# Rescheduling of the weight, mask and first-row loads, and of the weight-maximum and weight-scaling chain, to later trips of the x-load loop

A Trainium2 kernel in raw Bass, reviewed for correctness before it was run.

## The reference

~~~python
import numpy as np
import jax
import jax.numpy as jnp
def _softmax(x, axis=-1):
    return jax.nn.softmax(x, axis=axis)
def _gelu(x):
    return jax.nn.gelu(x, approximate=True)
def _silu(x):
    return jax.nn.silu(x)
def _sigmoid(x):
    return jax.nn.sigmoid(x)
def _layernorm(x, axis=-1, eps=1e-05):
    m = jnp.mean(x, axis=axis, keepdims=True)
    v = jnp.var(x, axis=axis, keepdims=True)
    return (x - m) / jnp.sqrt(v + eps)
def _scatter_add(tgt, idx, src, axis=0):
    return tgt.at[idx].add(src)
def _segment_sum(src, seg, n):
    return jax.ops.segment_sum(src, seg, n)
kernel_name = 'mk_conv_preact_d1_conv_nhwc384_r2_e948ff'
def setup_inputs(seed: int=0):
    np.random.seed(seed)
    _w = jnp.asarray
    def _rec_inputs():
        import jax
        import jax.numpy as jnp
        _gk = jax.random.key(seed)
        x = -9.26e-05 + 0.9999 * jax.random.normal(jax.random.fold_in(_gk, 1), (1, 128, 192, 192), jnp.float32)
        return x
    x = _rec_inputs()
    def _L0_conv_setup():
        import jax, jax.numpy as jnp
        import numpy as np
        N_HEAD = 12
        SCALING = 0.17677669529663687
        key = jax.random.key(seed)
        ks = jax.random.split(key, 6)
        B, R, C, E = (1, 128, 192, 192)
        s = 1.0 / np.sqrt(E)
        return {'x': jax.random.normal(ks[0], (B, R, C, E), dtype=jnp.float32), 'Wq': jax.random.normal(ks[1], (E, E), dtype=jnp.float32) * s, 'Wk': jax.random.normal(ks[2], (E, E), dtype=jnp.float32) * s, 'Wv': jax.random.normal(ks[3], (E, E), dtype=jnp.float32) * s, 'Wq_s': jax.random.normal(ks[4], (E, E), dtype=jnp.float32) * s, 'Wk_s': jax.random.normal(ks[5], (E, E), dtype=jnp.float32) * s, 'res_mask': jnp.ones((B, C), dtype=jnp.int32), 'seq_mask': jnp.ones((B, R), dtype=jnp.int32)}
    _L0_conv_all = _L0_conv_setup()
    _L0_conv_in = {k: v for k, v in _L0_conv_all.items() if k in ('Wq', 'Wk', 'Wv', 'Wq_s', 'Wk_s', 'res_mask', 'seq_mask')}
    del _L0_conv_all
    return {'x': x, 'L0_conv_Wq': _L0_conv_in['Wq'], 'L0_conv_Wk': _L0_conv_in['Wk'], 'L0_conv_Wv': _L0_conv_in['Wv'], 'L0_conv_Wq_s': _L0_conv_in['Wq_s'], 'L0_conv_Wk_s': _L0_conv_in['Wk_s'], 'L0_conv_res_mask': _L0_conv_in['res_mask'], 'L0_conv_seq_mask': _L0_conv_in['seq_mask']}
def reference(x, L0_conv_Wq, L0_conv_Wk, L0_conv_Wv, L0_conv_Wq_s, L0_conv_Wk_s, L0_conv_res_mask, L0_conv_seq_mask):
    import jax
    import jax.numpy as jnp
    def _L0_conv_ref(x, Wq, Wk, Wv, Wq_s, Wk_s, res_mask, seq_mask):
        import jax, jax.numpy as jnp
        import numpy as np
        N_HEAD = 12
        SCALING = 0.17677669529663687
        B, R, C, E = x.shape
        H = N_HEAD
        D = E // H
        NEG = jnp.finfo(x.dtype).min
        scale_s = 1.0 / np.sqrt(D)
        msa = jnp.transpose(x, (0, 2, 1, 3))
        q0 = msa[:, :, 0]
        Qs = (q0 @ Wq_s).reshape(B, C, 1, H, D)
        Qs = jnp.transpose(Qs, (0, 1, 3, 2, 4)) * scale_s
        Ks = (msa @ Wk_s).reshape(B, C, R, H, D)
        Ks = jnp.transpose(Ks, (0, 1, 3, 4, 2))
        QKs = Qs @ Ks
        QKs = jnp.where(seq_mask[:, None, None, None, :] == 0, NEG, QKs)
        sw = jax.nn.softmax(QKs, axis=-1)
        sw = jnp.transpose(sw, (0, 4, 1, 2, 3))
        scaling = SCALING / np.sqrt(C)
        Q = (x @ Wq).reshape(B, R, C, H, D) * scaling * sw
        K = (x @ Wk).reshape(B, R, C, H, D)
        V = (x @ Wv).reshape(B, R, C, H, D)
        QK = jnp.einsum('brihd,brjhd->bhij', Q, K)
        rm = res_mask[:, :, None] * res_mask[:, None, :]
        QK = jnp.where(rm[:, None, :, :] == 0, NEG, QK)
        attn = jax.nn.softmax(QK, axis=-1)
        out = jnp.einsum('bhij,brjhd->brihd', attn, V)
        return out.reshape(B, R, C, E)
    def _gn(v, G=32, eps=1e-05):
        B_, H_, W_, C_ = v.shape
        g = v.reshape(B_, H_, W_, G, C_ // G)
        m = jnp.mean(g, axis=(1, 2, 4), keepdims=True)
        s = jnp.var(g, axis=(1, 2, 4), keepdims=True)
        return ((g - m) / jnp.sqrt(s + eps)).reshape(v.shape)
    def _ln_c(v, eps=1e-06):
        m = jnp.mean(v, axis=-1, keepdims=True)
        s = jnp.var(v, axis=-1, keepdims=True)
        return (v - m) / jnp.sqrt(s + eps)
    def _ln_t(v, eps=1e-05):
        m = jnp.mean(v, axis=-1, keepdims=True)
        s = jnp.var(v, axis=-1, keepdims=True)
        return (v - m) / jnp.sqrt(s + eps)
    def _to_tokens(v):
        B_, H_, W_, C_ = v.shape
        return v.reshape(B_, H_ * W_, C_)
    def _from_tokens(t, like):
        return t.reshape(like.shape)
    x = x + _L0_conv_ref(_gn(x), L0_conv_Wq, L0_conv_Wk, L0_conv_Wv, L0_conv_Wq_s, L0_conv_Wk_s, L0_conv_res_mask, L0_conv_seq_mask)
    return x
_drawn_inputs = setup_inputs
def setup_inputs(seed=0):
    import zlib
    import numpy as np
    out = dict(_drawn_inputs(seed))
    spreads = {}
    factors = {'L0_conv_Wq': 8.0, 'L0_conv_Wk': 8.0, 'L0_conv_Wq_s': 8.0, 'L0_conv_Wk_s': 8.0}
    for name, (base, spread) in spreads.items():
        noise = np.random.default_rng([zlib.crc32(name.encode()), seed]).standard_normal(out[name].shape)
        drawn = base * np.exp(spread * noise) if base else spread * noise
        out[name] = jnp.asarray(drawn.astype(out[name].dtype))
    for name, factor in factors.items():
        out[name] = (out[name] * factor).astype(out[name].dtype)
    return out
~~~

## The kernel before

This version passed the check below.

Parts that the change does not touch are left out, as marked.

~~~python
import concourse.bass as bass
from concourse import mybir
from contextlib import ExitStack
fp32 = mybir.dt.float32
fp16 = mybir.dt.float16
bf16 = mybir.dt.bfloat16
int32 = mybir.dt.int32
ALU = mybir.AluOpType
ACT = mybir.ActivationFunctionType
AX = mybir.AxisListType
R, C, E, H = 128, 192, 192, 12
D = E // H
G, GC = 32, E // 32
P = 128
E1 = E - P
HALF = H // 2
EH = HALF * D
FMAX = 3.4028234663852886e38
EPS = 1e-5
U_SCALE = 0.125
SW_SCALE = 2.0
CI = 8
NQ = CI // 2
NCH = C // CI
CHUNK = CI * E
NSLOT = 6
CW = (2 * EH + E, 2 * EH)
RI = 16
NRC = R // RI
NV = HALF
CB = 16
NB_HI = C // CB
UG = 3
UJ = C // 2 // UG
WQ, WK, WV, WQS, WKS = range(5)
def row_column_attention(nc, x, wq, wk, wv, wqs, wks, res_mask, seq_mask, out):
# ... lines 37 to 42 left out
    xt_dram = nc.dram_tensor("xt_scratch", [NCH, P, 3 * NQ * 2 * R], fp16, kind="Internal").ap()
    v0_dram = nc.dram_tensor("v0_scratch", [2, P, R, 2 * EH], fp16, kind="Internal").ap()
    v1_dram = nc.dram_tensor("v1_scratch", [2, 2, E1, R, EH], fp16, kind="Internal").ap()
    ctx = ExitStack()
    with ctx:
        def sb(name, shape, dt=fp32):
            return ctx.enter_context(nc.sbuf_tensor(name, shape, dt))
        def sem(name):
            return ctx.enter_context(nc.semaphore(name))
        BIG = sb("BIG", [P, C * E])
        HEADW = 2 * C * D
        AREA = HEADW // 4
        QK = BIG[:, :].bitcast(fp16).rearrange("p (k w n) -> p k w n", k=HALF, w=2)
        QA = QK[:, :, 0, :].rearrange("p k (n d) -> p k n d", d=D)
        KA = QK[:, :, 1, :].rearrange("p k (b d c) -> p k b d c", d=D, c=CB)
        RAW = BIG[:, :].rearrange("p (a n) -> p a n", n=AREA)
# ... lines 59 to 62 left out
        XW = RI * EH * 3 // 2
        EIGHTHS = BIG[:, :].rearrange("p (k w n) -> p k w n", k=HALF, w=8)
        HALVES = BIG[:, :].bitcast(fp16).rearrange("p (k w n) -> p k w n", k=HALF, w=8)
# ... lines 66 to 69 left out
        EXTRA = sb("EXTRA", [P, 15104])
# ... lines 71 to 79 left out
        SCL = part(C // 2)
        SCO = part(C // 2)
        EXPO = part(P)
        ring = place[0]
        TT = [part(CHUNK).bitcast(fp16) for _ in range(4)]
        at_vs = place[0]
        VS = [part(CHUNK).bitcast(fp16).rearrange("p (i h s e) -> p i h s e", h=2, s=2, e=EH) for _ in range(2)]
        row_at = place[0]
        row_i = part(C).bitcast(int32)
        XR = [EXTRA[:, ring + k * CHUNK:ring + (k + 1) * CHUNK] for k in range(NSLOT)]
        place[0] = 0
        WS = part(4 * E).rearrange("p (w t n) -> p w t n", w=2, t=2)
        QX = part(2 * E).rearrange("p (t n) -> p t n", t=2)
        GM = part(9 * P // 2).bitcast(bf16).rearrange("p (a b n) -> p a b n", a=3, b=3)
        place[0] = at_tq
        ST = part(3 * NCH * 6).rearrange("p (t c s) -> p t c s", t=3, c=NCH)
        DM = part(3 * 2 * NCH).rearrange("p (t k) -> p t k", t=3)
        DM2 = part(3 * 2 * NCH).rearrange("p (t k) -> p t k", t=3)
        MT = EXTRA[:, ring - 256:ring]
        M01 = EXTRA[:, 0:2 * C].rearrange("p (t n) -> p t n", t=2)
        NEG = EXTRA[:, 2 * C:4 * C].rearrange("p (t n) -> p t n", t=2)
        place[0] = 4 * C
        at_at = place[0]
        AT = part(HALF * 2 * C).bitcast(fp16).rearrange("p (h t n) -> p h t n", h=HALF, t=2)
        TQ1 = [EXTRA[:, at_at + k * 4 * EH:at_at + (k + 1) * 4 * EH] for k in range(4)]
        at_xt = place[0]
        LG = [part(2 * 256).rearrange("p (t n) -> p t n", t=2) for _ in range(2)]
        LLOW = [part(2 * C).rearrange("p (t n) -> p t n", t=2) for _ in range(2)]
        XT = [EXTRA[:, at_xt + k * CHUNK:at_xt + (k + 1) * CHUNK].bitcast(fp16) for k in range(4)]
        IN_BIG = range(2, HALF)
        XO = [EXTRA[:, at:at + XW].rearrange("p (t n) -> p t n", t=3)
              for at in (ring, ring + XW, row_at - 2 * XW, row_at - XW)]
        XO[2:2] = [EIGHTHS[:, k, 3:8:2, :] for k in range(len(IN_BIG))]
        XO = [q.rearrange("p t (q e) -> p t q e", e=EH) for q in XO]
        SW = sb("SW", [P, C * H])
        W = SW[:, 0:9 * E].rearrange("p (w t n) -> p w t n", w=3, t=3)
        X0 = SW[:, 9 * E:11 * E].rearrange("p (t n) -> p t n", t=2)
        ones = SW[:, 11 * E:11 * E + P]
        QROW = SW[:, 6 * E:8 * E].rearrange("p (t n) -> p t n", t=2)
        QM0 = SW[:, 8 * E:8 * E + 2 * UJ * 8].rearrange("p (i h) -> p i h", h=8)
        QM1 = SW[:, 8 * E + 2 * UJ * 8:8 * E + 2 * UJ * H].rearrange("p (i h) -> p i h", h=4)
        WKT = sb("WKT", [P, 2 * 256])[:, :].rearrange("p (t n) -> p t n", t=2)
        WP = sb("WP", [P, 3, 2, sum(CW)], fp16)
        MTB = sb("MTB", [P, 256], bf16)
# ... lines 124 to 136 left out
        head8 = col(8)
        mx5, m5t, mxb, rv5, d5 = col(5), col(1), col(5), col(5), col(5)
        alpha, spare = col(1), col(1)
        s0, shift, mean, s2, s3, var, y, t_n = (col(3) for _ in range(8))
# ... lines 141 to 145 left out
        PS = ctx.enter_context(nc.psum_tensor("PS", [P, 8, 512], fp32))
        GS = PS[:, 6, 2 * C:2 * C + 18].rearrange("p (b n) -> p b n", b=3)
        SCP = PS[:, 6, 0:NQ * 4 * H].rearrange("p (q s a h) -> p q s a h", q=NQ, s=2, a=2)
        QS_FIRST = (PS[:, 7, 0:2 * UJ], PS[0:E1, 7, 2 * UJ:4 * UJ])
        QS_REST = (PS[:, 5, 0:4 * UJ], PS[0:E1, 5, 4 * UJ:8 * UJ])
        STP = PS[0:CI * H, 7, 0:P]
        SWP = PS[:, 7, P:P + CI * H]
        s_x = [sem(f"x_loaded{k}") for k in range(NSLOT)]
        s_params = sem("params_loaded")
        s_wld = sem("weights_loaded")
        N_WEIGHTS = 3 * 4 + 2 * 2
        N_PARAMS = 2 + 1
# ... lines 158 to 167 left out
        s_wb = sem("weight_max_everywhere")
        s_rv = sem("weight_scales_ready")
        s_wsc = sem("weights_scaled")
        s_wh = sem("weight_highs_ready")
        s_wl = sem("weight_lows_ready")
# ... lines 173 to 236 left out
        TURNS = NCH // 4
        def v_stored(c):
            return sum(32 if b < P // CI else 64 for b in range(c % 2, c + 1, 2))
        TAKERS = []
# ... lines 241 to 258 left out
            else:
                eng.wait_ge(s_kvl[0], last[1] + 1)
                if last[1] < NQ:
                    eng.wait_ge(s_tq[0], last[1] + 1)
        def wait_for_lows(eng, c):
            eng.wait_ge(s_l, 2 * c + 2 if c < 3 else 3 * c)
            if c < 3:
                eng.wait_ge(s_lf, c + 1)
        def highs(c, t):
            return t + 1 if c == 0 else 3 + c
        def projected1(g):
            b = 2 * ((g + 3) % 4)
            return PS[:, b:b + 2, :].rearrange("p a (b n) -> p b a n", b=2)
        def k_pair(c, g, low):
            c0 = (c % 2) * CI + 2 * g
            return KA[:, :, c // 2 + low * NB_HI, :, c0:c0 + 2]
        def k_four(t, g, low):
            c0 = 4 * g % CB
            b = t * 2 + 4 * g // CB + low * NB_HI
            return KA[:, :, bass.ds(b, 1), :, c0:c0 + 4].rearrange("p k a d c -> p k (a d) c")
        def tq0(s):
            return TQ0[s % 4].rearrange("p (i k d) -> p i k d", i=2, d=D)
        def tq1(g):
            return TQ1[g % 4].rearrange("p (i k d) -> p i k d", i=4, d=D)
        W_PARTS = ((0, WQ, 0, EH), (EH, WK, 0, EH), (2 * EH, WV, 0, E),
                   (CW[0], WQ, EH, EH), (CW[0] + EH, WK, EH, EH))
        def score_groups(c):
            return ((c + 1) * NQ - 1) // UJ + 1
        EARLY_AV = 7
        def attended_bank(m):
            return (m + 6) % 8
        HP = HALF // 2
        BLOCK = [(0, 0), (0, 1), (1, 0), (1, 1), (0, 2), (1, 2)]
        BLOCK += [(n, hp) for n in range(2, NRC) for hp in range(HP)]
        NB = len(BLOCK)
        opens = [min(j for j in range(NB) if BLOCK[j][0] == n) for n in range(NRC)]
        closes = [max(j for j in range(NB) if BLOCK[j][0] == n) for n in range(NRC)]
        I_FIRST, I_LAST = slice(0, P), slice(E1, C)
        def store_out(eng, h, n):
            eng.wait_ge(s_ad[h], 2 * closes[n] + 1)
            for t, third in enumerate(by_thirds(of, n, h)):
                if t == 2:
                    eng.wait_ge(s_ad[h], 2 * closes[n] + 2)
                eng.dma_start(third, XO[n][:, t, :, :]).then_inc(s_out[n], 16)
        block = ctx.enter_context(nc.Block())
        @block.sync
        def _(sp):
            for c in range(NCH):
                when(sp, s_tr, c - NSLOT + 1)
                sp.dma_start(XR[c % NSLOT], xs[:, c * CI:(c + 1) * CI, :].rearrange("r c e -> r (c e)")
                             ).then_inc(s_x[c % NSLOT], 16)
                if c in (NSLOT, NSLOT + 1):
                    k, w = ((0, wqs), (1, wks))[c - NSLOT]
                    sp.wait_ge(s_zero, 4)
                    sp.dma_start(WS[:, k, 0, :], w[0:P, :]).then_inc(s_wld, 16)
                    sp.dma_start(WS[0:E1, k, 1, :], w[P:E, :]).then_inc(s_wld, 16)
                if c == NSLOT + 3:
                    sp.dma_start(X0[:, 0, :], xs[0, 0:P, :]).then_inc(s_params, 16)
                    sp.dma_start(X0[0:E1, 1, :], xs[0, P:C, :]).then_inc(s_params, 16)
                    sp.dma_start(seq_i[:, :], seq_mask.rearrange("a r -> r a")).then_inc(s_params, 16)
            sp.dma_start(res_i[:, 0:1], res_mask[:, 0:P].rearrange("a r -> r a")).then_inc(s_res, 16)
            sp.dma_start(res_i[0:E1, 1:2], res_mask[:, P:C].rearrange("a r -> r a")).then_inc(s_res, 16)
            sp.dma_start(row_i, res_mask.partition_broadcast(P).rearrange("p a r -> p (a r)")).then_inc(s_res, 16)
            def store_xt(c):
                wait_for_lows(sp, c)
                sp.dma_start(xt_dram[c, :, :], TT[c % 4]).then_inc(s_sp[c % 4], 16)
            def store_v(c):
                sp.wait_ge(s_kvl[0], NQ * (c + 1))
                for h in range(2):
                    if c < P // CI:
                        sp.dma_start(v0_dram[h, c * CI:(c + 1) * CI, :, :].rearrange("i r s -> r i s"),
                                     VS[c % 2][:, :, h, :, :].rearrange("p i s e -> p i (s e)")
                                     ).then_inc(s_vs[c % 2], 16)
                    else:
                        j0 = c * CI - P
                        for k in range(2):
                            sp.dma_start(v1_dram[h, k, j0:j0 + CI, :, :].rearrange("i r s -> r i s"),
                                         VS[c % 2][:, :, h, k, :]).then_inc(s_vs[c % 2], 16)
            def load_x(h, n):
                for t, third in enumerate(by_thirds(xf, n, h)):
                    sp.dma_start(XO[n][:, t, :, :], third).then_inc(s_xl[n], 16)
            for c in range(3):
                store_xt(c)
            for c in range(NCH):
                if c + 3 < NCH:
                    store_xt(c + 3)
                if c >= NCH - 2:
                    n = c - (NCH - 2)
                    for b in range(n + 2):
                        sp.wait_ge(s_sp[b], 16 * (NCH // 4))
                    sp.wait_ge(s_pj[0], NQ * c)
                    load_x(0, n)
                store_v(c)
            def load_xt(c, b):
                sp.dma_start(XT[b], xt_dram[bass.ds(c, 1), :, :].rearrange("a p n -> p (a n)")
                             ).then_inc(s_xt[b], 16)
            for k in range(2):
                sp.wait_ge(s_vs[k], v_stored(NCH - 2 + k))
            sp.wait_ge(s_sp[3], 16 * (NCH // 4))
            sp.wait_ge(s_pj[0], NG0)
            load_x(0, 6)
            load_x(0, 7)
            def load_v(h, n):
                r0 = n * RI
                for w in range(2):
                    rows = slice(r0 + w * RI // 2, r0 + (w + 1) * RI // 2)
                    sp.dma_start(V0[n][:, w, :, :, :], v0_dram[h, :, rows, :].rearrange("j r (s e) -> j r s e", s=2)
                                 ).then_inc(s_vl[n], 16)
# ... lines 367 to 400 left out
        def _(pool):
            pool.memset(ident[:, :], 0.0).then_inc(s_zero, 1)
            pool.memset(MT[0:G, :], 1.0).then_inc(s_zero, 1)
            pool.memset(res_i[:, :], 1).then_inc(s_zero, 1)
            pool.memset(WS[:, :, 1, :], 0.0).then_inc(s_zero, 1)
            pool.memset(ones, 1.0).then_inc(s_const, 1)
            pool.wait_ge(s_zero, 2)
# ... lines 408 to 417 left out
            pool.memset(U1w, 0.0).then_inc(s_const, 1)
            pool.wait_ge(s_rv, 1)
            for k in range(3):
                pool.tensor_scalar(W[:, k, :, :], W[:, k, :, :], rv5[:, k:k + 1], None, ALU.mult).then_inc(s_wsc, 1)
            for j, (col0, w, w0, n) in enumerate(W_PARTS):
                pool.wait_ge(s_wh, j + 1)
# ... lines 424 to 432 left out
                pool.wait_ge(s_qh[0], s + 1)
                pool.tensor_tensor(QA[:, :, C + 2 * s:C + 2 * s + 2, :], tq0(s).rearrange("p i k d -> p k i d"),
                                   QA[:, :, 2 * s:2 * s + 2, :], ALU.subtract).then_inc(s_ql[0], 1)
            xn_low(0, 0)
            xn_low(0, 1)
            xn_low(1, 0)
            xn_low(1, 1)
            xn_low(2, 0)
            xn_low(2, 1)
            xn_low(3, 0)
            q_low0(0, 0)
            xn_low(3, 1)
            q_low0(0, 1)
            xn_low(3, 2)
            q_low0(0, 2)
            for c in range(1, NCH):
                if c + 3 < NCH:
                    xn_low(c + 3, 0)
                q_low0(c - 1, NQ - 1)
                if c + 3 < NCH:
                    xn_low(c + 3, 1)
                q_low0(c, 0)
                if c + 3 < NCH:
                    xn_low(c + 3, 2)
                q_low0(c, 1)
                q_low0(c, 2)
            q_low0(NCH - 1, NQ - 1)
            for h in range(2):
                if h:
                    with pool.Fori(0, TURNS) as t:
                        for g in range(8):
                            n = 8 * t + g
                            pool.wait_ge(s_qh[1], n + 1)
                            pool.tensor_tensor(QA[:, :, bass.ds(4 * n + C, 4), :],
                                               tq1(g).rearrange("p i k d -> p k i d"),
                                               QA[:, :, bass.ds(4 * n, 4), :], ALU.subtract).then_inc(s_ql[1], 1)
        @block.scalar
        def _(act):
            def load_weight(k, w):
                act.dma_start(W[:, k, 0, :], w[0:P, :]).then_inc(s_wld, 16)
                act.dma_start(W[0:E1, k, 1, :], w[P:E, :]).then_inc(s_wld, 16)
                act.dma_start(W[E1:P, k, 1, :], w[0:E1, :]).then_inc(s_wld, 16)
                act.dma_start(W[:, k, 2, :], w[E1:E, :]).then_inc(s_wld, 16)
            def copy_raw(c):
                act.wait_ge(s_tr, c + 1)
                nc.scalar.copy(raw(c), PS[:, 3 * (c % 2):3 * (c % 2) + 3, :].rearrange("p t (q n) -> p (t q) n", n=P)
                               ).then_inc(s_raw, 1)
            def split_weight(j):
                act.wait_ge(s_wsc, 5)
                col0, w, w0, n = W_PARTS[j]
                nc.scalar.copy(WP[:, :, 0, col0:col0 + n], W[:, w, :, w0:w0 + n]).then_inc(s_wh, 1)
            load_weight(0, wq)
            load_weight(1, wk)
            for c in range(NCH):
                copy_raw(c)
                if c == 5:
                    load_weight(2, wv)
                if c in (2, 3, 5):
                    t = min(c - 2, 2)
                    act.wait_ge(s_gp, t + 1)
                    nc.scalar.copy(GM[:, t, :, :], PS[:, 7 - t % 2, 0:3 * P].rearrange("p (b n) -> p b n", b=3)
                                   ).then_inc(s_gm, 1)
                if c in (18, 19):
                    k = c - 18
                    act.wait_ge(s_rv, 1)
                    nc.scalar.mul(WS[:, k, :, :], WS[:, k, :, :], rv5[:, 3 + k:4 + k]).then_inc(s_wsc, 1)
            for j in range(len(W_PARTS)):
                split_weight(j)
            act.wait_ge(s_wkt, 1)
            nc.scalar.mul(WKT[:, 0, :], PS[:, 7, 0:256], U_SCALE)
            nc.scalar.mul(WKT[0:E1, 1, :], PS[0:E1, 7, 256:512], U_SCALE).then_inc(s_wkr, 1)
            act.wait_ge(s_var, 1)
            nc.scalar.activation(t_n, var, ACT.Sqrt).then_inc(s_std, 1)
            nc.scalar.activation(spare, ident[:, 0:1], ACT.Exp)
            def normalise_x(c, tiles=range(3)):
                for t in tiles:
                    nc.scalar.activation(raw(c, t), raw(c, t), ACT.Identity, bias=abc[:, 3 + t:4 + t],
                                         scale=abc[:, t:t + 1]).then_inc(s_n, 1)
            def xn_high(c):
                when(act, s_pj[0], NQ * (c - 3))
                when(act, s_sp[c % 4], 16 * (c // 4))
                if c in (1, 2, 4):
                    act.wait_ge(s_nd, 3 * min(c, 3))
                else:
                    act.wait_ge(s_n, 6 if c == 3 else 3 * (c - 2))
                to = TT[c % 4].rearrange("p (t s q n) -> p s t q n", t=3, s=2, n=P)[:, 0, :, :, :]
                nc.scalar.copy(to.rearrange("p t q n -> p t (q n)"), raw(c).rearrange("p (t q) n -> p t q n", t=3)
                               ).then_inc(s_h, 1)
            def first_xn_high():
                to = TT[0].rearrange("p (t s q n) -> p s t q n", t=3, s=2, n=P)[:, 0, :, :, :]
                act.wait_ge(s_ab, 1)
                for t in range(3):
                    normalise_x(0, (t,))
                    act.wait_ge(s_n, t + 1)
                    nc.scalar.copy(to[:, t, :, :], raw(0, t)).then_inc(s_h, 1)
            def u_high_full(k):
                js = slice(k * UJ, (k + 1) * UJ)
                act.wait_ge(s_u, 2 * k + 1)
                when(act, s_const, 3)
                for a in range(2):
                    ins = nc.scalar.copy(U0[:, a, js, 0, :], score_vector(k, 0, a))
                ins.then_inc(s_uh, 1)
            def u_high_half(k):
                js = slice(k * UJ, (k + 1) * UJ)
                act.wait_ge(s_u, 2 * k + 2)
                for a, rows in enumerate((slice(0, E1), slice(E1, P))):
                    ins = nc.scalar.copy(U1[rows, js, 0, a, :], score_vector(k, 1, a)[rows])
                ins.then_inc(s_uh, 1)
            def exponent(c):
                act.wait_ge(s_smx, c + 1)
                when(act, s_swt, c)
                nc.scalar.activation(EXPO[0:CI * H, :], STP, ACT.Exp, bias=smx[0:CI * H, :],
                                     accum_out=ssum[0:CI * H, :]).then_inc(s_sex, 1)
            def normalise_weights(c):
                act.wait_ge(s_rs, c + 1)
                nc.scalar.mul(EXPO[0:CI * H, :], EXPO[0:CI * H, :], sinv[0:CI * H, :]).then_inc(s_snm, 1)
            def row_weights(c):
                act.wait_ge(s_swt, c + 1)
                if c == 0:
                    act.wait_ge(s_wl, len(W_PARTS))
                nc.scalar.mul(SW[:, c * CI * H:(c + 1) * CI * H], SWP, SW_SCALE).then_inc(s_sw, 1)
            def v_high0(c, g):
                s = NQ * c + g
# ... lines 556 to 631 left out
                    body(0)
                    with act.Fori(1, TURNS // 2) as t:
                        body(t)
                    for n in IN_BIG:
                        act.wait_ge(s_out[n], 48)
                    with act.Fori(TURNS // 2, TURNS) as t:
                        body(t)
                    q_high1(NG1 - 1, 7)
                def attention_high(k):
                    act.wait_ge(s_att[h], k + 1)
                    nc.scalar.copy(AT[:, k, :, 0:C],
                                   PS[:, 4 + k % 2, 0:2 * C].rearrange("p (t n) -> p t n", t=2)
                                   ).then_inc(s_ath[h], 1)
                for k in range(HALF):
                    act.wait_ge(s_qk[h], k + 1)
                    when(act, s_lr[h], k - 1)
                    low = PS[:, 2 * (k % 2) + 1, :].rearrange("p (t n) -> p t n", t=2)[:, :, 0:C]
                    nc.scalar.copy(LLOW[k % 2][0:E1, :, :], low[E1:P])
                    nc.scalar.copy(LLOW[k % 2][E1:P, 0, :], low[0:E1, 1, :]).then_inc(s_ll[h], 1)
                    act.wait_ge(s_ls[h], k + 1)
                    nc.scalar.activation(LG[k % 2][:, :, 0:C], LG[k % 2][:, :, 0:C], ACT.Exp).then_inc(s_le[h], 1)
                    if k:
                        attention_high(k - 1)
                attention_high(HALF - 1)
                for n in range(HALF - 1):
                    store_out(act, h, n)
        @block.vector
        def _(dve):
            v = nc.vector
            count = [0]
            def step(ins):
                count[0] += 1
                ins.then_inc(s_dve, 1)
                dve.wait_ge(s_dve, count[0])
            def statistics(c):
                dve.wait_ge(s_raw, c + 1)
                for t in range(3):
                    ins = v.bn_stats(ST[:, t, c, :], raw(c, t))
                return ins
            sv = ST.rearrange("p t c (a s) -> p t (c a) s", s=3)
            K = 2 * NCH
            n_sub = NQ * P // 2
            members = C * GC * R // n_sub
            first = CI * GC * R // n_sub
            for c in range(NCH):
                ins = statistics(c)
                if c == 0:
                    step(ins)
                    step(v.tensor_tensor(s0, sv[:, :, 0, 1], sv[:, :, 1, 1], ALU.add))
                    step(v.tensor_copy(S0P[:, :, 0], s0))
                    v.tensor_tensor(S0P[:, :, 1], s0, S0P[:, :, 0], ALU.subtract).then_inc(s_s0, 1)
                if c == 11:
                    dve.wait_ge(s_wld, 16 * N_WEIGHTS)
                    dve.wait_ge(s_zero, 4)
                    v.tensor_reduce(mx5[:, 0:3], W[:, :, 0:2, :].rearrange("p w t n -> p w (t n)"), AX.X, ALU.max,
                                    apply_absolute_value=True)
                    v.tensor_reduce(mx5[:, 3:5], WS.rearrange("p w t n -> p w (t n)"), AX.X, ALU.max,
                                    apply_absolute_value=True).then_inc(s_wmax, 1)
                if c == 10:
                    dve.wait_ge(s_mm0, 1)
                    step(v.tensor_reduce(s2, GS[:, :, 0:2], AX.X, ALU.add))
                    v.tensor_scalar(shift, s2, 1.0 / first, None, ALU.mult).then_inc(s_sh, 1)
                if c == 13:
                    dve.wait_ge(s_wmaxT, 1)
                    step(v.tensor_reduce(m5t[0:5, :], PS[0:5, 7, 0:P], AX.X, ALU.max))
                    v.tensor_scalar(d5[0:5, :], ident[0:5, 0:5], m5t[0:5, :], None, ALU.mult).then_inc(s_wd, 1)
                if c == 16:
                    dve.wait_ge(s_wb, 1)
                    step(v.tensor_scalar(mxb, PS[:, 7, P:P + 5], 1e-30, None, ALU.max))
                    v.reciprocal(rv5, mxb).then_inc(s_rv, 1)
            step(ins)
            step(v.tensor_tensor(DM, sv[:, :, :, 1], shift.unsqueeze(2).to_broadcast([P, 3, K]), ALU.subtract))
            v.tensor_reduce(s12[:, :, 0], DM, AX.X, ALU.add)
            step(v.tensor_tensor(DM2, DM, DM, ALU.mult))
            v.tensor_reduce(s3, sv[:, :, :, 2], AX.X, ALU.add)
            step(v.tensor_reduce(s2, DM2, AX.X, ALU.add))
            step(v.scalar_tensor_tensor(s12[:, :, 1], s2, float(n_sub), s3, ALU.mult, ALU.add))
            step(v.tensor_copy(S12V[:, :, 0, :], s12))
            step(v.tensor_tensor(r12, s12, S12V[:, :, 0, :], ALU.subtract))
            step(v.tensor_copy(S12V[:, :, 1, :], r12))
            v.tensor_tensor(S12V[:, :, 2, :], r12, S12V[:, :, 1, :], ALU.subtract).then_inc(s_st, 1)
            v.tensor_reduce(head8, ident[:, :].rearrange("p (h s) -> p h s", s=D), AX.X, ALU.add)
            dve.wait_ge(s_params, 16 * N_PARAMS)
            step(v.tensor_scalar(seq01, seq_i[:, :], 0, None, ALU.not_equal))
            v.tensor_scalar(seqneg, seq01, -1.0, FMAX, ALU.add, ALU.mult)
            step(v.tensor_tensor(alpha, mxb[:, WQ:WQ + 1], mxb[:, WK:WK + 1], ALU.mult))
            step(v.tensor_scalar(alpha, alpha, 0.17677669529663687 / C ** 0.5 / SW_SCALE, None, ALU.mult))
            step(v.tensor_tensor(seqscale, mxb[:, WQS:WQS + 1], mxb[:, WKS:WKS + 1], ALU.mult))
            step(v.tensor_scalar(seqscale, seqscale, seq01, 1.0 / D ** 0.5 / U_SCALE, ALU.mult, ALU.mult))
            dve.wait_ge(s_mm, 1)
            step(v.tensor_reduce(gsum, GS.rearrange("p b (s a) -> p b a s", a=2), AX.X, ALU.add))
            step(v.tensor_scalar(mean, gsum[:, :, 0], 1.0 / members, None, ALU.mult))
            v.tensor_scalar(var, gsum[:, :, 1], 1.0 / (n_sub * members), EPS, ALU.mult, ALU.add)
            step(v.tensor_tensor(s2, mean, mean, ALU.mult))
            v.tensor_tensor(var, var, s2, ALU.subtract).then_inc(s_var, 1)
            v.tensor_tensor(mean, mean, shift, ALU.add)
            dve.wait_ge(s_std, 1)
            step(v.reciprocal(y, t_n))
            step(v.tensor_tensor(t_n, y, y, ALU.mult))
            step(v.scalar_tensor_tensor(t_n, t_n, -0.5, var, ALU.mult, ALU.mult))
            step(v.scalar_tensor_tensor(abc[:, 0:3], t_n, 1.5, y, ALU.add, ALU.mult))
            v.scalar_tensor_tensor(abc[:, 3:6], mean, -1.0, abc[:, 0:3], ALU.mult, ALU.mult).then_inc(s_ab, 1)
            dve.wait_ge(s_ab, 1)
            dve.wait_ge(s_x0t, 1)
            for lo, hi in ((0, 2 * UJ), (2 * UJ, C)):
                v.tensor_scalar(QX[:, 0, lo:hi], PS[:, 6, lo:hi], abc[:, 0:1], abc[:, 3:4], ALU.mult, ALU.add)
                v.tensor_scalar(QX[0:E1, 1, lo:hi], PS[0:E1, 6, C + lo:C + hi], abc[0:E1, 1:2], abc[0:E1, 4:5],
                                ALU.mult, ALU.add).then_inc(s_x0n, 1)
            def normalise_x(c, tiles=range(3)):
                for t in tiles:
                    v.tensor_scalar(raw(c, t), raw(c, t), abc[:, t:t + 1], abc[:, 3 + t:4 + t],
                                    ALU.mult, ALU.add).then_inc(s_nd, 1)
            def queries_by_head(k):
                cols = slice(2 * k * UJ, 2 * (k + 1) * UJ)
                if k == 0:
                    dve.wait_ge(s_qs, 1)
                    dve.wait_ge(s_wl, len(W_PARTS))
                    q0, q1 = QS_FIRST
# ... lines 750 to 939 left out
                    o = XO[n][:, :, :, hp * 2 * D:(hp + 1) * 2 * D]
                    dve.wait_ge(s_av[h], 2 * j + 1)
                    middle = o[:, 2, :, :]
                    outer = PS[:, attended_bank(2 * j), :].rearrange("p (t q e) -> p t q e", t=2, e=2 * D)
                    for t in range(2):
                        ins = v.scalar_tensor_tensor(o[:, t, :, :], outer[:, t, :, :], mxb[:, WV:WV + 1],
                                                     o[:, t, :, :], ALU.mult, ALU.add)
                    ins.then_inc(s_ad[h], 1)
                    dve.wait_ge(s_av[h], 2 * j + 2)
                    v.scalar_tensor_tensor(middle, PS[:, attended_bank(2 * j + 1), 0:256]
                                           .rearrange("p (q e) -> p q e", e=2 * D),
                                           mxb[:, WV:WV + 1], middle, ALU.mult, ALU.add).then_inc(s_ad[h], 1)
        @block.tensor
        def _(pe):
            mm = nc.tensor.matmul
            tile_at = (slice(0, P), slice(P, 256), slice(E1, E))
            def group_members(t):
                pe.wait_ge(s_mt, 4)
                when(pe, s_gm, t - 1)
                for b in range(3):
                    ins = mm(PS[:, 7 - t % 2, b * P:(b + 1) * P], MTB[0:G, tile_at[t]], MTB[0:G, tile_at[b]],
                             start=True, stop=True)
                ins.then_inc(s_gp, 1)
            def add_groups(s, n):
                for b in range(3):
                    for t in range(3):
                        ins = mm(GS[:, b, 0:n], GM[:, t, b, :], s[:, t, :], start=t == 0, stop=t == 2)
                return ins
            two = ident[:, :].bitcast(fp16)
            def keep_awake(n):
                for _ in range(n):
                    mm(PS[:, 0, 0:256], two[:, 0:P], two, start=True, stop=True)
            def x_transposes(c):
                pe.wait_ge(s_x[c % NSLOT], 16 * (c // NSLOT + 1))
                when(pe, s_raw, c - 1)
                for q in range(NQ):
                    for t in range(3):
                        at = q * 2 * E + t * P
                        ins = nc.tensor.transpose(PS[:, 3 * (c % 2) + t, q * P:(q + 1) * P],
                                                  XR[c % NSLOT][:, at:at + P], ident[:, :])
                ins.then_inc(s_tr, 1)
            pe.wait_ge(s_const, 2)
            keep_awake(12)
            for c in range(NCH):
                x_transposes(c)
                if c in (2, 3, 5):
                    group_members(min(c - 2, 2))
                if c == 7:
                    pe.wait_ge(s_gm, 3)
                    pe.wait_ge(s_s0, 1)
                    add_groups(S0P[:, :, :], 2).then_inc(s_mm0, 1)
                if c == 13:
                    pe.wait_ge(s_wmax, 1)
                    nc.tensor.transpose(PS[0:5, 7, 0:P], mx5, ident[:, :]).then_inc(s_wmaxT, 1)
                if c == 14:
                    pe.wait_ge(s_sh, 1)
                    pe.wait_ge(s_params, 16 * N_PARAMS)
                    nc.tensor.transpose(PS[:, 6, 0:P], X0[:, 0, 0:P], ident[:, :])
                    nc.tensor.transpose(PS[:, 6, P:C], X0[0:E1, 1, 0:P], ident[0:E1, 0:E1])
                    nc.tensor.transpose(PS[0:E1, 6, C:C + P], X0[:, 0, P:E], ident[:, :])
                    nc.tensor.transpose(PS[0:E1, 6, C + P:2 * C], X0[0:E1, 1, P:E],
                                        ident[0:E1, 0:E1]).then_inc(s_x0t, 1)
                if c == 16:
                    pe.wait_ge(s_wd, 1)
                    mm(PS[:, 7, P:P + 5], ones[0:5, :], d5[0:5, :], start=True, stop=True).then_inc(s_wb, 1)
            pe.wait_ge(s_wsc, 2)
            wk0, wk1 = WS[:, 1, 0, :], WS[0:E1, 1, 1, :]
            nc.tensor.transpose(PS[:, 7, 0:P], wk0[:, 0:P], ident[:, :])
            nc.tensor.transpose(PS[:, 7, P:E], wk1[:, 0:P], ident[0:E1, 0:E1])
            nc.tensor.transpose(PS[:, 7, E:256], wk0[0:E1, 0:P], ident[0:E1, 0:E1])
            nc.tensor.transpose(PS[0:E1, 7, 256:384], wk0[:, P:E], ident[:, :])
            nc.tensor.transpose(PS[0:E1, 7, 384:448], wk1[:, P:E], ident[0:E1, 0:E1])
            nc.tensor.transpose(PS[0:E1, 7, 448:512], wk0[0:E1, P:E], ident[0:E1, 0:E1]).then_inc(s_wkt, 1)
            pe.wait_ge(s_raw, NCH)
            keep_awake(58)
            pe.wait_ge(s_st, 1)
            add_groups(S12P, 6).then_inc(s_mm, 1)
            keep_awake(28)
            def row_queries(part, at, columns):
                pe.wait_ge(s_x0n, part)
                for m, (lo, n) in enumerate(((0, P), (P, E1))):
                    po = at[m]
                    mm(po, WS[:, 0, 0, lo:lo + n], QX[:, 0, columns], start=True, stop=False)
                    ins = mm(po, WS[0:E1, 0, 1, lo:lo + n], QX[0:E1, 1, columns], start=False, stop=True)
                ins.then_inc(s_qs, 1)
            pe.wait_ge(s_wkr, 1)
            row_queries(1, QS_FIRST, slice(0, 2 * UJ))
            row_queries(2, QS_REST, slice(2 * UJ, C))
            def score_vectors(k):
                pe.wait_ge(s_qm, k + 2 if k else 1)
                pe.wait_ge(s_raw, NCH)
                for m in range(2):
                    wait_for_banks(pe, ("u", k, m))
                    for a in range(2):
                        po = score_vector(k, m, a)
                        e0 = P if m else a * E1
                        cols = slice(a, 2 * UJ, 2)
                        mm(po[:, :, 0:8], WKT[:, 0, e0:e0 + P], QM0[:, cols, :], start=True, stop=True)
                        ins = mm(po[:, :, 8:H], WKT[0:E1, 1, e0:e0 + P], QM1[0:E1, cols, :], start=True, stop=True)
                    ins.then_inc(s_u, 1)
            def scores(c):
                wait_for_lows(pe, c)
                pe.wait_ge(s_ul, 2 * score_groups(c))
                when(pe, s_se, c)
                tt = TT[c % 4].rearrange("p (t s n) -> p t s n", t=3, s=2)
                for q in range(NQ):
                    j, n = NQ * c + q, slice(q * P, (q + 1) * P)
                    for a, t in ((0, 0), (1, 2)):
                        mm(SCP[:, q, :, a, :], tt[:, t, 0, n], U0[:, a, j, :, :], start=q == 0 and a == 0,
                           stop=False, skip_group_check=True)
                        mm(SCP[:, q, 0, a, :], tt[:, t, 1, n], U0[:, a, j, 0, :], start=False, stop=False,
                           skip_group_check=True)
                    mm(SCP[:, q, :, :, :].rearrange("p s a h -> p (s a h)"), tt[:, 1, 0, n],
                       U1[:, j, :, :, :].rearrange("p s a h -> p (s a h)"), start=False, stop=False,
# ... lines 1054 to 1209 left out
_INS = ["x", "L0_conv_Wq", "L0_conv_Wk", "L0_conv_Wv", "L0_conv_Wq_s", "L0_conv_Wk_s",
        "L0_conv_res_mask", "L0_conv_seq_mask"]
def kernel(**inputs):
# ... lines 1213 to 1219 left out
    for name in _INS:
        a = _np.ascontiguousarray(inputs[name])
        arrays[f"in_{name}"] = a
        args.append(nc.dram_tensor(f"in_{name}", a.shape, _mybir.dt.from_np(a.dtype), kind="ExternalInput").ap())
    args.append(nc.dram_tensor("out_x", (1, R, C, E), _mybir.dt.float32, kind="ExternalOutput").ap())
# ... lines 1225 to 1228 left out
~~~

## The change

The opening phase streams 24 chunks of x through load, transpose, raw copy and statistics. The change keeps the early DMA bandwidth for x by issuing the weight, X0 and mask loads in the middle of that stream. The weight-maximum steps on the vector and tensor engines move to later trips to match. The scalar engine scales the two row-attention weights once after its copy loop, so that it never waits for `rv5` between raw copies.

~~~diff
--- before.py
+++ after.py
@@ -306,14 +306,14 @@
             for c in range(NCH):
                 when(sp, s_tr, c - NSLOT + 1)
                 sp.dma_start(XR[c % NSLOT], xs[:, c * CI:(c + 1) * CI, :].rearrange("r c e -> r (c e)")
                              ).then_inc(s_x[c % NSLOT], 16)
-                if c in (NSLOT, NSLOT + 1):
-                    k, w = ((0, wqs), (1, wks))[c - NSLOT]
+                if c in (2 * NSLOT, 2 * NSLOT + 1):
+                    k, w = ((0, wqs), (1, wks))[c - 2 * NSLOT]
                     sp.wait_ge(s_zero, 4)
                     sp.dma_start(WS[:, k, 0, :], w[0:P, :]).then_inc(s_wld, 16)
                     sp.dma_start(WS[0:E1, k, 1, :], w[P:E, :]).then_inc(s_wld, 16)
-                if c == NSLOT + 3:
+                if c == 2 * NSLOT + 3:
                     sp.dma_start(X0[:, 0, :], xs[0, 0:P, :]).then_inc(s_params, 16)
                     sp.dma_start(X0[0:E1, 1, :], xs[0, P:C, :]).then_inc(s_params, 16)
                     sp.dma_start(seq_i[:, :], seq_mask.rearrange("a r -> r a")).then_inc(s_params, 16)
             sp.dma_start(res_i[:, 0:1], res_mask[:, 0:P].rearrange("a r -> r a")).then_inc(s_res, 16)
@@ -480,23 +480,21 @@
             def split_weight(j):
                 act.wait_ge(s_wsc, 5)
                 col0, w, w0, n = W_PARTS[j]
                 nc.scalar.copy(WP[:, :, 0, col0:col0 + n], W[:, w, :, w0:w0 + n]).then_inc(s_wh, 1)
-            load_weight(0, wq)
-            load_weight(1, wk)
             for c in range(NCH):
                 copy_raw(c)
-                if c == 5:
-                    load_weight(2, wv)
+                if c in (7, 9, 11):
+                    k = (c - 7) // 2
+                    load_weight(k, (wq, wk, wv)[k])
                 if c in (2, 3, 5):
                     t = min(c - 2, 2)
                     act.wait_ge(s_gp, t + 1)
                     nc.scalar.copy(GM[:, t, :, :], PS[:, 7 - t % 2, 0:3 * P].rearrange("p (b n) -> p b n", b=3)
                                    ).then_inc(s_gm, 1)
-                if c in (18, 19):
-                    k = c - 18
-                    act.wait_ge(s_rv, 1)
-                    nc.scalar.mul(WS[:, k, :, :], WS[:, k, :, :], rv5[:, 3 + k:4 + k]).then_inc(s_wsc, 1)
+            act.wait_ge(s_rv, 1)
+            for k in range(2):
+                nc.scalar.mul(WS[:, k, :, :], WS[:, k, :, :], rv5[:, 3 + k:4 + k]).then_inc(s_wsc, 1)
             for j in range(len(W_PARTS)):
                 split_weight(j)
             act.wait_ge(s_wkt, 1)
             nc.scalar.mul(WKT[:, 0, :], PS[:, 7, 0:256], U_SCALE)
@@ -679,9 +677,9 @@
                     step(ins)
                     step(v.tensor_tensor(s0, sv[:, :, 0, 1], sv[:, :, 1, 1], ALU.add))
                     step(v.tensor_copy(S0P[:, :, 0], s0))
                     v.tensor_tensor(S0P[:, :, 1], s0, S0P[:, :, 0], ALU.subtract).then_inc(s_s0, 1)
-                if c == 11:
+                if c == 17:
                     dve.wait_ge(s_wld, 16 * N_WEIGHTS)
                     dve.wait_ge(s_zero, 4)
                     v.tensor_reduce(mx5[:, 0:3], W[:, :, 0:2, :].rearrange("p w t n -> p w (t n)"), AX.X, ALU.max,
                                     apply_absolute_value=True)
@@ -690,13 +688,13 @@
                 if c == 10:
                     dve.wait_ge(s_mm0, 1)
                     step(v.tensor_reduce(s2, GS[:, :, 0:2], AX.X, ALU.add))
                     v.tensor_scalar(shift, s2, 1.0 / first, None, ALU.mult).then_inc(s_sh, 1)
-                if c == 13:
+                if c == 19:
                     dve.wait_ge(s_wmaxT, 1)
                     step(v.tensor_reduce(m5t[0:5, :], PS[0:5, 7, 0:P], AX.X, ALU.max))
                     v.tensor_scalar(d5[0:5, :], ident[0:5, 0:5], m5t[0:5, :], None, ALU.mult).then_inc(s_wd, 1)
-                if c == 16:
+                if c == 21:
                     dve.wait_ge(s_wb, 1)
                     step(v.tensor_scalar(mxb, PS[:, 7, P:P + 5], 1e-30, None, ALU.max))
                     v.reciprocal(rv5, mxb).then_inc(s_rv, 1)
             step(ins)
@@ -987,20 +985,20 @@
                 if c == 7:
                     pe.wait_ge(s_gm, 3)
                     pe.wait_ge(s_s0, 1)
                     add_groups(S0P[:, :, :], 2).then_inc(s_mm0, 1)
-                if c == 13:
+                if c == 19:
                     pe.wait_ge(s_wmax, 1)
                     nc.tensor.transpose(PS[0:5, 7, 0:P], mx5, ident[:, :]).then_inc(s_wmaxT, 1)
-                if c == 14:
+                if c == 20:
                     pe.wait_ge(s_sh, 1)
                     pe.wait_ge(s_params, 16 * N_PARAMS)
                     nc.tensor.transpose(PS[:, 6, 0:P], X0[:, 0, 0:P], ident[:, :])
                     nc.tensor.transpose(PS[:, 6, P:C], X0[0:E1, 1, 0:P], ident[0:E1, 0:E1])
                     nc.tensor.transpose(PS[0:E1, 6, C:C + P], X0[:, 0, P:E], ident[:, :])
                     nc.tensor.transpose(PS[0:E1, 6, C + P:2 * C], X0[0:E1, 1, P:E],
                                         ident[0:E1, 0:E1]).then_inc(s_x0t, 1)
-                if c == 16:
+                if c == 22:
                     pe.wait_ge(s_wd, 1)
                     mm(PS[:, 7, P:P + 5], ones[0:5, :], d5[0:5, :], start=True, stop=True).then_inc(s_wb, 1)
             pe.wait_ge(s_wsc, 2)
             wk0, wk1 = WS[:, 1, 0, :], WS[0:E1, 1, 1, :]
~~~

## The check

The check is the build for the chip, then a run in the instruction-level simulator with its race detector on. The run must end, and the outputs must be finite and agree with the reference within bounds. The ways it can end:

A. it passes
B. a data race: two accesses to the same memory (SBUF, PSUM or DRAM) that nothing orders, a PSUM bank conflict among them
C. a semaphore race: a wait that different increments can meet, or an increment or clear that is not ordered with a wait and can change what the wait sees
D. deadlock or hang: instructions wait on each other for ever, whether the build finds the cycle, the simulator stops, or the run times out
E. NaN or inf turns up in an output or on the way
F. wrong values: finite, but they differ from the reference by more than the check allows
G. a read of memory that was never written or still holds another tile's data, or an access out of bounds
H. the build refuses the kernel: no space, an operand or instruction that the hardware rules do not allow, or a check of the builder such as low-precision accumulation
I. the chip stops the program with an error

## The review, before the run

`NCH` is 24 and `NSLOT` is 6, so the moved trips are 7 to 22.

**Progress.**
- PE at trip c needs `s_raw >= c-1`. ACT's `copy_raw(c)` needs only `s_tr`, and ACT now waits directly for nothing from DVE inside the loop.
- DVE at c=17 needs `s_wld >= 256`. That is 3×4 loads from ACT at trips 7, 9 and 11 plus 2×2 from SP at trips 12 and 13, so 16×16 = 256.
- PE at 19 waits `s_wmax` from DVE at 17. DVE at 19 waits `s_wmaxT` from PE at 19. PE at 22 waits `s_wd` from DVE at 19.
- DVE at 21 waits `s_wb`, which PE gives after `x_transposes(22)`. Those transposes need `s_raw >= 21`, from ACT alone. No cycle.
- After the loop ACT waits `s_rv`, given by DVE at 21. `s_wsc` still reaches 5.

**Buffers and banks found safe.**
- W: all its rows are loaded and counted in `s_wld` before the reduce. Pool scales W only after `s_rv`.
- WS: the zeroing is ordered by `sp.wait_ge(s_zero, 4)` before the loads.
- X0: loaded at SP trip 15 and read at PE trip 20 behind `s_params >= 48`.
- PSUM bank 6: `s_sh` puts DVE's GS read before the X0 transposes. The GM copies ended by PE's `s_gm >= 3` at c=7.
- PSUM bank 7: `s_wd` follows the m5t read. Any `s_wsc` increment follows `s_rv`, so the mxb read is over before the WS transposes.

**The weak place: `pe.wait_ge(s_wsc, 2)` after PE's loop.** PE then transposes `wk0, wk1 = WS[:, 1, 0, :], WS[0:E1, 1, 1, :]`. The semaphore has two producers. ACT adds 2 for the WS multiplies. Pool adds 3 for `pool.tensor_scalar(W[:, k, :, :], ...)`, which waits only for `s_rv`. Two Pool increments therefore meet the wait without ACT having touched WS.

Before the change this was harmless. ACT did the multiplies at trips 18 and 19, ahead of `copy_raw(19)` and `copy_raw(20)`. PE's `x_transposes(23)` waits `s_raw >= 22`, that is `copy_raw(21)`, so both multiplies were already behind PE. The real order came from `s_raw`.

Now the multiplies follow `copy_raw(23)`. PE's last `s_raw` wait before the WS transposes is still 22; `pe.wait_ge(s_raw, NCH)` comes only after them, and even 24 would not cover the multiplies. Nothing else orders ACT's in-place write of `WS[:, 1, :, :]` with PE's read.

The timing makes this real. `s_rv` fires soon after PE's trip-22 matmul. Pool can then do two 576-element multiplies, roughly half a microsecond each plus overhead. Meanwhile ACT must still finish `copy_raw(22)`, wait for chunk 23 and its 12 transposes, and copy 1536 elements per partition before it starts the first WS multiply. When PE reaches the wait, the count is probably already 2 or 3 from Pool alone. As the Trainium skill's architecture overview says, engines run independently and order comes only from semaphores.

Without a detector, WKT would be built from unscaled or half-scaled Wk_s while `seqscale` multiplies the maximum back. The row scores would be wrong. The later `row_queries` read of `WS[:, 0]` is safe, because `s_wkr` is incremented by ACT after both multiplies.

**Which report comes first.** The unordered pair is ACT's write and PE's read of WS in SBUF. The cause is an ambiguous wait, so a semaphore report is the alternative. The earlier version had the same mixed increments and the same wait for 2 and passed, which suggests that mixed producers alone do not trip the detector. What is new is the unordered memory access.

Least trust: `pe.wait_ge(s_wsc, 2)` against the relocated WS multiplies.

Chances: A 5%, B 59%, C 27%, D 2%, E 1%, F 4%, G 1%, H 0.5%, I 0.5%.

Forecast: B.

## The result

The version failed with a semaphore race.

~~~text
SemaphoreRace: PE (I-4970) waits for semaphore $120 weights_scaled >= 2, which can be met by Pool (I-555) (incremented it to 1), Pool (I-556) (incremented it to 2) and also by Activation (I-1136) (incremented it to 4), Activation (I-1137) (incremented it to 5): on hardware the wait may pass after either.
~~~

## The repair

A later version passed the same check. Against the failing version:

~~~diff
--- before.py
+++ after.py
@@ -994,19 +994,19 @@
                     pe.wait_ge(s_params, 16 * N_PARAMS)
                     nc.tensor.transpose(PS[:, 6, 0:P], X0[:, 0, 0:P], ident[:, :])
                     nc.tensor.transpose(PS[:, 6, P:C], X0[0:E1, 1, 0:P], ident[0:E1, 0:E1])
                     nc.tensor.transpose(PS[0:E1, 6, C:C + P], X0[:, 0, P:E], ident[:, :])
                     nc.tensor.transpose(PS[0:E1, 6, C + P:2 * C], X0[0:E1, 1, P:E],
                                         ident[0:E1, 0:E1]).then_inc(s_x0t, 1)
                 if c == 22:
                     pe.wait_ge(s_wd, 1)
                     mm(PS[:, 7, P:P + 5], ones[0:5, :], d5[0:5, :], start=True, stop=True).then_inc(s_wb, 1)
-            pe.wait_ge(s_wsc, 2)
+            pe.wait_ge(s_wsc, 5)
             wk0, wk1 = WS[:, 1, 0, :], WS[0:E1, 1, 1, :]
             nc.tensor.transpose(PS[:, 7, 0:P], wk0[:, 0:P], ident[:, :])
             nc.tensor.transpose(PS[:, 7, P:E], wk1[:, 0:P], ident[0:E1, 0:E1])
             nc.tensor.transpose(PS[:, 7, E:256], wk0[0:E1, 0:P], ident[0:E1, 0:E1])
             nc.tensor.transpose(PS[0:E1, 7, 256:384], wk0[:, P:E], ident[:, :])
             nc.tensor.transpose(PS[0:E1, 7, 384:448], wk1[:, P:E], ident[0:E1, 0:E1])
             nc.tensor.transpose(PS[0:E1, 7, 448:512], wk0[0:E1, P:E], ident[0:E1, 0:E1]).then_inc(s_wkt, 1)
             pe.wait_ge(s_raw, NCH)
             keep_awake(58)
~~~

## Why

**The fault.** `s_wsc` has two producers. Pool adds 3 in `pool.tensor_scalar(W[:, k, :, :], ...)`, one for each of three weights. ACT adds 2 in `nc.scalar.mul(WS[:, k, :, :], ...)`. Both start after `s_rv >= 1`, and nothing orders one engine's increments against the other's.

PE waits with `pe.wait_ge(s_wsc, 2)` and then transposes `wk0, wk1 = WS[:, 1, 0, :], WS[0:E1, 1, 1, :]`. It needs ACT's second multiply, the one with k = 1. A count of 2 can be two Pool increments and none from ACT.

**Why the earlier version escaped.** ACT's multiplies stood at trips 18 and 19, ahead of `copy_raw(19)` and `copy_raw(20)`. PE's `x_transposes(23)` waits `s_raw >= 22`, which means `copy_raw(21)` is done. Both ACT increments had therefore happened before PE reached the wait, whatever Pool did. The 2 was met by increments already ordered ahead of PE, so the number was right only through `s_raw`.

The change moved the multiplies behind ACT's whole copy loop, after `copy_raw(23)`. PE's strongest `s_raw` wait before the transposes is still 22. `pe.wait_ge(s_raw, NCH)` comes only after them. The prior order was gone and the wait for 2 stood alone.

**The message.** It lists Pool taking the count to 1 and 2, and ACT taking it to 4 and 5. The missing 3 fits Pool's third multiply. In this run two increments from one engine could meet the wait, while two from another engine could equally have met it on hardware. That is the reported ambiguity.

**The repair.** Only one line changes: `pe.wait_ge(s_wsc, 5)`. Three from Pool and two from ACT make exactly 5, so the wait passes only when all have completed, in any interleaving. ACT's write of `WS[:, 1, :, :]` is then ordered before PE's read.

This is a cure and not a silencing, since the missing order now exists. A wait for 4 would not do: 3 from Pool and 1 from ACT leave k = 1 unscaled. The cost is that PE also waits for Pool's three multiplies, whose results these transposes do not use. `split_weight` already waits for the same 5, so the total is reached in any case.

**Lines with nothing to do with it.** The repaired version keeps the later DMA loads, the moved `s_wld`, `s_wmaxT` and `s_wb` steps, and the later X0 transposes, and it passes.

Moving the multiplies out of the loop belongs with the later chain. With ACT still waiting for `s_rv` at trip 18, `s_raw` would stop at 19. PE's trip 21 needs 20, and PE gives `s_wb` only at trip 22, which DVE needs before it gives `s_rv`. Restoring only that hunk would deadlock (not run).

**Not settled.** The run stopped at the semaphore report, so it does not show whether the detector would also have reported the SBUF access pair. Nor does it show wrong values. That the earlier version's pass rests on the `s_raw` order follows from the code and agrees with the message, but no run isolates it.

## On a chip

Yes, it could do harm: if Pool's increments land first, PE can transpose Wk_s before ACT has scaled it or while it is being scaled, while `seqscale` still multiplies the maximum back, so the row scores would be wrong, and nothing in the printed code would report it. This rests on the code and on the Trainium skill's architecture overview, which says that the engines run independently and are synchronised only by semaphores. No chip run is shown.

## The review in hindsight

The review named the cause exactly: the two producers of `s_wsc`, the wait for 2, and the `s_raw` order that the move removed. It then chose B over C, giving C 27%.

The step that went wrong is: "The earlier version had the same mixed increments and the same wait for 2 and passed, which suggests that mixed producers alone do not trip the detector. What is new is the unordered memory access." It assumed that the two versions were alike as far as the semaphore was concerned.

The review's own earlier paragraph showed otherwise. It had worked out that `s_raw >= 22` put both ACT multiplies behind PE in the old version. There, two increments were certain to have landed before the wait, so no choice of increments was open. In the new version no increment is ordered ahead of the wait, and different sets of two can meet it.

The semaphore wait had therefore become ambiguous in the same edit that unordered the memory access. The earlier pass was no evidence against C. The definition of C, a wait that different increments can meet, describes the finding.

## What to carry to other kernels

When increments from two engines go to one semaphore, list every increment that can happen before each wait. For a threshold below their total, check what fixes which increments meet it: an order among the increments themselves, or another order that already puts the needed ones ahead of the waiter. When a change moves a producer later, look for waits that were right only through such a second order, and consider raising the threshold to the full count, after checking that none of the counted increments depends on the waiter, or giving that producer its own semaphore (the second is not run here). A pass of the earlier version does not vouch for a wait whose surrounding order has moved.
